# A change to a kernel

A Trainium2 kernel in raw Bass. Each change is traced through the code before it is run; then its result is given, and at the end why.

## The inputs

From the reference program:

~~~python
kernel_name = 'mk_xattn_seq_d4_seqx_r8_04a61a'
~~~

The reference program's inputs, by name, type and shape:

~~~text
x: float32 [16, 128, 256]
ctx_2048: float32 [16, 128, 256]
mask_Bx1x2048_bf1: bool [16, 1, 256]
mask_1x1xSxS2_fc1: float32 [1, 1, 128, 128]
mask_Bx1xSxS2_ff1: float32 [16, 1, 128, 128]
L0_xattn_ln1_scale: float32 [256]
L0_xattn_ln1_offset: float32 [256]
L0_xattn_wq1: float32 [256, 2048]
L0_xattn_bq1: float32 [2048]
L0_xattn_wk1: float32 [256, 2048]
L0_xattn_bk1: float32 [2048]
L0_xattn_wv1: float32 [256, 2048]
L0_xattn_bv1: float32 [2048]
L0_xattn_wo1: float32 [2048, 256]
L0_xattn_bo1: float32 [256]
L0_xattn_bias_k1: float32 [1, 1, 16, 128]
L0_xattn_bias_v1: float32 [1, 1, 16, 128]
L0_xattn_ln2_scale: float32 [256]
L0_xattn_ln2_offset: float32 [256]
L0_xattn_wq2: float32 [256, 2048]
L0_xattn_bq2: float32 [2048]
L0_xattn_wk2: float32 [256, 2048]
L0_xattn_bk2: float32 [2048]
L0_xattn_wv2: float32 [256, 2048]
L0_xattn_bv2: float32 [2048]
L0_xattn_wo2: float32 [2048, 256]
L0_xattn_bo2: float32 [256]
L0_xattn_bias_k2: float32 [1, 1, 16, 128]
L0_xattn_bias_v2: float32 [1, 1, 16, 128]
L0_xattn_ln_mlp_scale: float32 [256]
L0_xattn_ln_mlp_offset: float32 [256]
L0_xattn_w_fc1: float32 [256, 1024]
L0_xattn_b_fc1: float32 [1024]
L0_xattn_w_fc2: float32 [1024, 256]
L0_xattn_b_fc2: float32 [256]
L1_xattn_Wq: float32 [128, 128]
L1_xattn_bq: float32 [128]
L1_xattn_Wk: float32 [128, 128]
L1_xattn_bk: float32 [128]
L1_xattn_Wv: float32 [128, 128]
L1_xattn_bv: float32 [128]
L2_xattn_ln1_s: float32 [256]
L2_xattn_ln1_b: float32 [256]
L2_xattn_w_qkv: float32 [256, 768]
L2_xattn_b_qkv: float32 [768]
L2_xattn_w_ao: float32 [256, 256]
L2_xattn_b_ao: float32 [256]
L2_xattn_ln2_s: float32 [256]
L2_xattn_ln2_b: float32 [256]
L2_xattn_w_q: float32 [256, 256]
L2_xattn_b_q: float32 [256]
L2_xattn_w_kv: float32 [256, 512]
L2_xattn_b_kv: float32 [512]
L2_xattn_w_co: float32 [256, 256]
L2_xattn_b_co: float32 [256]
L2_xattn_ln3_s: float32 [256]
L2_xattn_ln3_b: float32 [256]
L2_xattn_w1: float32 [256, 1024]
L2_xattn_b1: float32 [1024]
L2_xattn_w2: float32 [1024, 256]
L2_xattn_b2: float32 [256]
L3_xattn_Wq: float32 [128, 128]
L3_xattn_Wk: float32 [128, 128]
L3_xattn_Wv: float32 [128, 128]
L3_xattn_Wo: float32 [128, 128]
L3_xattn_ln_q_g: float32 [128]
L3_xattn_ln_q_b: float32 [128]
L3_xattn_ln_kv_g: float32 [128]
L3_xattn_ln_kv_b: float32 [128]
L3_xattn_ffn_ln_g: float32 [128]
L3_xattn_ffn_ln_b: float32 [128]
L3_xattn_W1: float32 [128, 256]
L3_xattn_b1: float32 [256]
L3_xattn_W2: float32 [256, 128]
L3_xattn_b2: float32 [128]
~~~

## The kernel

This version passes the check below. Parts that the changes do not touch are left out, as marked.

~~~python
from contextlib import ExitStack
import numpy as np
import concourse.bass as bass
from concourse import mybir
from concourse.alu_op_type import AluOpType as ALU
F32 = mybir.dt.float32
F32R = mybir.dt.float32r
I32 = mybir.dt.int32
U8 = mybir.dt.uint8
ACT = mybir.ActivationFunctionType
X_AXIS = mybir.AxisListType.X
P = 128
B = 16
D = 256
DC = D // P
EPS = 1e-5
BANK = 512
H0 = 16
PAIRS = H0 // 2
GROUP = 4
GROUPS = B // GROUP
# ... lines 22 to 28 left out
ROUNDS = B // SLOTS
HN = 16
# ... lines 31 to 33 left out
PACK = 4
PACKS = HN // PACK
STEPS = HN // PACK
QUAD = P // PACK
UNITS = D // P
SHIFT = 3 * QUAD
HALF_HEADS = HN // 2
# ... lines 41 to 43 left out
        self.sums, self.mean_var, self.rstd, self.shifted, self.work = sums, mean_var, rstd, shifted, work
class FeedForward:
    def __init__(self, sem):
        self.chain = sem("ff_chain")
        self.rows_normed = sem("ff_rows_normed")
        self.turned = sem("ff_turned")
# ... lines 50 to 54 left out
class FeedForward3:
    def __init__(self, sem):
        self.chain = sem("ff3_chain")
        self.x_copied = sem("ff3_x_copied")
        self.turned = sem("ff3_turned")
        self.rows_normed = sem("ff3_rows_normed")
# ... lines 61 to 65 left out
class Masked:
    def __init__(self, sem, name):
# ... lines 68 to 72 left out
        self.rows_normed = sem(f"{name}_rows_normed")
        self.turned = sem(f"{name}_turned")
# ... lines 75 to 78 left out
        self.spread = sem(f"{name}_spread")
# ... lines 80 to 84 left out
        self.exp_ready = sem(f"{name}_exp_ready")
        self.probs_turned = sem(f"{name}_probs_turned")
        self.probs_copied = sem(f"{name}_probs_copied")
        self.sums = sem(f"{name}_sums")
        self.sums_copied = sem(f"{name}_sums_copied")
        self.sums_turned = sem(f"{name}_sums_turned")
# ... lines 91 to 95 left out
class Packed:
    def __init__(self, sem, name):
        self.prep_chain = [sem(f"{name}_prep_chain{k}") for k in range(2)]
# ... lines 99 to 107 left out
        self.q_low = sem(f"{name}_q_low")
        self.k_low = sem(f"{name}_k_low")
        self.spread = sem(f"{name}_spread")
# ... lines 111 to 114 left out
        self.max_turned = sem(f"{name}_max_turned")
        self.max_high = sem(f"{name}_max_high")
        self.max_low = sem(f"{name}_max_low")
        self.max_moved = sem(f"{name}_max_moved")
        self.shifted = sem(f"{name}_shifted")
        self.exp_ready = sem(f"{name}_exp_ready")
        self.sums = sem(f"{name}_sums")
        self.sums_copied = sem(f"{name}_sums_copied")
        self.sums_turned = sem(f"{name}_sums_turned")
        self.heads_taken = sem(f"{name}_heads_taken")
        self.result = sem(f"{name}_result")
        self.x_added = sem(f"{name}_x_added")
class Schedule:
    def __init__(self, turned, q, q_side, k, v):
# ... lines 129 to 134 stand in the diff
        self.engine, self.sem, self.base, self.steps = engine, sem, base, 0
    def mark(self, instruction):
        self.steps += 1
        instruction.then_inc(self.sem, 1)
    def join(self):
        self.engine.wait_ge(self.sem, self.base + self.steps)
    def link(self, instruction):
        self.mark(instruction)
        self.join()
NEWTON = 3 * 3
def inverse_root(dve, chain, out, var, shifted, work, guess=True, newton=range(NEWTON)):
    if guess:
        chain.link(dve.tensor_scalar(shifted, var, EPS, None, ALU.add))
        chain.link(dve.tensor_scalar(out.bitcast(I32), shifted.bitcast(I32), -0.5, 1597463007.0,
                                     ALU.mult, ALU.add))
    for k in newton:
        if k % 3 == 0:
            chain.link(dve.scalar_tensor_tensor(work, out, -0.5, out, ALU.mult, ALU.mult))
        elif k % 3 == 1:
            chain.link(dve.tensor_tensor(work, work, shifted, ALU.mult))
        else:
            chain.link(dve.scalar_tensor_tensor(out, work, 1.5, out, ALU.add, ALU.mult))
def row_statistics(dve, chain, rows, stats, idle):
# ... lines 158 to 161 left out
    dve.sem_inc(idle, 1)
# ... lines 163 to 197 left out
def after(engine, sem, count):
    if not isinstance(count, int) or count > 0:
        engine.wait_ge(sem, count)
# ... lines 201 to 203 left out
def program(nc, t, out, outer):
    def sem(name):
        return outer.enter_context(nc.semaphore(name))
    def sbuf(scope, name, shape, dtype=F32):
        return scope.enter_context(nc.sbuf_tensor(name, shape, dtype))
    bank = [outer.enter_context(nc.psum_tensor(f"bank{k}", [P, BANK], F32)) for k in range(8)]
    x = sbuf(outer, "x", [P, B, D])
    zero = sbuf(outer, "zero", [P, 1])
    ident = sbuf(outer, "ident", [P, P])
    norm_rows = sbuf(outer, "norm_rows", [P, SLOTS, D])
    stats = Statistics(
        sums=sbuf(outer, "stat_sums", [P, 4, 6]), mean_var=sbuf(outer, "mean_var", [P, 4, 2]),
        rstd=sbuf(outer, "rstd", [P, 4]), shifted=sbuf(outer, "stat_shifted", [P, 4]),
        work=sbuf(outer, "stat_work", [P, 4]))
# ... lines 218 to 253 left out
    with ExitStack() as scope1:
# ... lines 255 to 263 left out
        probs_t = [sbuf(scope1, f"probs_t{k}", [P, BANK]) for k in range(8)]
# ... lines 265 to 268 left out
        part_of_head = sbuf(scope1, "part_of_head", [P, PACK])
        wq_packed = sbuf(scope1, "wq_packed", [P, PACKS, PACK, QUAD])
        wk_packed = sbuf(scope1, "wk_packed", [P, PACKS, PACK, QUAD])
        q_packed = [sbuf(scope1, f"q_packed{u}", [P, PACKS, D], F32R) for u in range(SLOTS)]
        k_packed = [sbuf(scope1, f"k_packed{u}", [P, PACKS, D], F32R) for u in range(SLOTS)]
        keys_in = [sbuf(scope1, f"keys_in{u}", [P, D]) for u in range(SLOTS)]
        sums_copy = sbuf(scope1, "sums_copy", [P, PACKS, D])
# ... lines 276 to 305 left out
        with ExitStack() as scope_spread:
            q_spread = [sbuf(scope_spread, f"q_spread{u}", [P, HN, D], F32R) for u in range(SLOTS)]
# ... lines 308 to 325 left out
    idle = sem("idle")
# ... lines 327 to 336 left out
    rows_normed = sem("rows_normed")
# ... lines 338 to 351 left out
    exp_ready = sem("exp_ready")
# ... lines 353 to 361 left out
    later_loaded = sem("later_loaded")
    weights2_loaded = sem("weights2_loaded")
    attention2_loaded = sem("attention2_loaded")
    masks_ready = sem("masks_ready")
    masks_turned = sem("masks_turned")
    head_steps = sem("head_steps")
    setup_chain = sem("setup_chain")
    std_ready = sem("std_ready")
    out_stored = sem("out_stored")
    result_ready = sem("result_ready")
    ff = FeedForward(sem)
    ff3 = FeedForward3(sem)
    pk = Packed(sem, "pk")
# ... lines 375 to 380 stand in the diff
    pk.heads_copied = sem("pk_heads_copied")
    packed_ready = sem("packed_ready")
    score_bank = [bank[0], bank[1]]
    turn_bank = [bank[2], bank[3]]
    project_bank = [bank[0], bank[1]]
    wide_scores = [bank[2], bank[3]]
    wide_heads = [bank[4], bank[5]]
    wide_turned = bank[6]
    out_bank = bank[7]
    head_scores = [bank[0], bank[1], bank[2]]
    shifted_bank = [bank[3], bank[4]]
    sum_bank = bank[5][:, 0:D]
    spare = bank[5][:, D:2 * D]
# ... lines 394 to 444 left out
    def _(pe):
# ... lines 446 to 460 left out
        def turn_normed(layer, g):
            r = GROUPS * layer + g
            pe.wait_ge(rows_normed, GROUP * (r + 1))
# ... lines 464 to 476 left out
        def pairs(layer):
# ... lines 478 to 480 left out
            def project(gg, k, pair, piece):
                kind, half = piece // 2, piece % 2
                slot, n = k // GROUPS % 2, k % GROUPS
# ... lines 484 to 508 left out
            def window(g, k, pair, core, carry, following):
                gg = g + PAIRS * GROUPS * layer
                for b in range(GROUP):
                    ss = GROUP * gg + b
                    if core:
# ... lines 514 to 516 left out
                        if carry or layer or b >= 2:
                            pe.wait_ge(exp_ready, ss - 1)
# ... lines 519 to 544 left out
                    if b >= 2 and core or b < 2 and carry:
                        a = (b - 2) % GROUP
                        slot = (k if b >= 2 else k - 1) // GROUPS % 2
# ... lines 548 to 559 left out
        def feed_forward(which, weights_loaded):
            s = ff
            def turn(r):
                pe.wait_ge(s.rows_normed, SLOTS * (r + 1))
# ... lines 564 to 567 left out
                last.then_inc(s.turned, 1)
# ... lines 569 to 586 left out
            first = ROUNDS * which
# ... lines 588 to 593 left out
        def packed_window(third, prepare, finish, values, at):
            s = pk
            def window(b, u, core, carry, following, ahead, further, next_turn, ahead_turn):
                n = b + B * third
                def turn_maxima(m, half, source):
                    pe.wait_ge(s.max_ready, HN * m + HALF_HEADS * (half + 1))
# ... lines 600 to 609 left out
                def turn_sums(unit):
                    pe.wait_ge(s.sums_copied, PACKS * n)
                    if unit and third:
                        pe.wait_ge(s.heads_taken, UNITS * (n - 1) + 1)
                    elif following:
                        pe.wait_ge(s.k_low, 2 * (n + 1) + 1 + max(unit, third))
                    elif unit or third:
                        pe.wait_ge(s.x_added, n - 1)
                    elif core:
                        pe.wait_ge(s.v_ready, n + 1)
                    else:
                        pe.wait_ge(s.heads_taken, UNITS * (n - 1))
                    for g in range(PACKS):
                        last = pe.transpose(side[max(unit, third)][:, g * P:(g + 1) * P], sums_copy[:, g, unit * P:(unit + 1) * P],
                                            ident[:, :])
                    last.then_inc(s.sums_turned, 1)
                for j in range(HN):
                    if core:
                        if j % HALF_HEADS == 0:
                            pe.wait_ge(s.max_moved, 32 * (2 * n + j // HALF_HEADS + 1))
                        after(pe, s.exp_ready, HN * n + j - 1)
                        for c in range(UNITS):
                            last = pe.matmul(shifted_bank[j % 2][:, c * D:(c + 1) * D], k_packed[u][:, j // PACK, c * P:(c + 1) * P],
                                             q_spread[u][:, j, :], start=True, stop=True)
                        last.then_inc(s.shifted, 1)
# ... lines 635 to 642 stand in the diff
                                             q_spread[1 - u][:, j, unit * P:(unit + 1) * P], k_packed[1 - u][:, j // PACK, :],
                                             start=True, stop=True)
                        last.then_inc(s.scores, 1)
                    if j % PACK == 1 and (j > 1 and core or j == 1 and carry):
                        g = (j - 5) // PACK if j > 1 else PACKS - 1
                        v = vn[u] if j > 1 else vn[1 - u]
                        if g == 0:
                            pe.wait_ge(s.v_ready, n + 1)
                        pe.wait_ge(s.exp_ready, HN * n + j - 1)
                        after(pe, s.sums_copied, PACKS * n + j // PACK - 1)
                        if j == 5:
                            pe.wait_ge(s.max_low, 2 * n + 2)
                        if j == 9 and third and carry:
                            pe.wait_ge(s.heads_copied, n - B)
                        if j == 13 and following:
                            pe.wait_ge(s.max_low, 2 * (n + 1) + 1)
                        for c in range(UNITS):
                            for m in range(PACK):
                                last = pe.matmul(sum_bank[m * QUAD:(m + 1) * QUAD, :], v[:, c, PACK * g + m, :],
                                                 probs_t[(PACK * g + m) % 8][:, c * D:(c + 1) * D], start=c == 0, stop=c == UNITS - 1)
                        last.then_inc(s.sums, 1)
                    if core and j == MAXIMA_TURNED[1]:
                        if carry:
                            pe.wait_ge(s.sums_copied, PACKS * n)
# ... lines 667 to 673 left out
                    if following and j == MAXIMA_TURNED[0]:
                        if core:
                            pe.wait_ge(s.sums_copied, PACKS * n + 2)
                        turn_maxima(n + 1, 0, maxima[1 - u])
                    if ahead and j == at.q[0]:
# ... lines 679 to 682 left out
                        elif carry:
                            pe.wait_ge(s.heads_taken, UNITS * (n - 1) + 1)
# ... lines 685 to 695 left out
                    if following and j == at.v:
                        if ahead and not third:
                            pe.wait_ge(s.q_low, 2 * (n + 2) + 1)
                        elif carry:
                            pe.wait_ge(s.heads_taken, UNITS * n)
# ... lines 701 to 706 left out
                    if ahead and j == at.k[0]:
# ... lines 708 to 710 left out
                        elif not third:
                            pe.wait_ge(s.q_low, 2 * (n + 2) + 1)
                        project("k", 0, 0)
                    if ahead and j == at.k[1]:
                        pe.wait_ge(s.q_low, 2 * (n + 2) + (1 if third else 2))
                        project("k", 1, 1)
            over_steps(pe, window)
        def layer1():
# ... lines 719 to 727 left out
            def prepare(b, n, j, core, following, ahead):
                pass
            def finish(n, j, core, following):
                if j == 9:
                    pe.wait_ge(s.heads_taken, UNITS * n)
# ... lines 733 to 738 left out
        def layer2(cross):
            s = n2
            pe.wait_ge(attention2_loaded, loads2_count)
            def window(b, u, core, carry, following, ahead, further, next_turn, ahead_turn):
                n = b + B * cross
                for j in range(STEPS):
                    g = STEPS * n + j
                    turns = j >= 2 and core or j < 2 and carry
                    if core:
                        if j == 0:
                            pe.wait_ge(s.qk_ready, n + 1)
                        pe.wait_ge(s.spread, g + 1)
# ... lines 751 to 753 left out
                    if turns:
                        pe.wait_ge(s.exp_ready, g - 1)
# ... lines 756 to 814 left out
        def layer3():
            s = pk
            pe.wait_ge(packed_ready, 2)
            def prepare(b, n, j, core, following, ahead):
                if ahead and j == 1:
                    pe.wait_ge(s.placed, 2 * (b + 3))
                    if following:
                        pe.wait_ge(s.q_low, 2 * (n + 1) + 2)
                    for k in range(4):
                        last = pe.transpose(side[0][:, k * P:(k + 1) * P], placed_packed[:, k // 2, k % 2 * P:(k % 2 + 1) * P],
                                            ident[:, :])
                    last.then_inc(s.turned, 1)
                if ahead and j == 9:
                    pe.wait_ge(s.rows_normed, b + 3)
                    for k in range(4):
                        last = pe.transpose(side[0][:, k * P:(k + 1) * P], norm_packed[:, k // 2, k % 2 * P:(k % 2 + 1) * P],
                                            ident[:, :])
                    last.then_inc(s.turned_back, 1)
# ... lines 833 to 888 left out
    def _(act):
# ... lines 890 to 894 left out
        def split_normed(layer, g):
# ... lines 896 to 905 left out
            for c in range(DC):
                act.wait_ge(normed_ready, DC * r + c + 1)
                act.activation(normed_high[:, c, g * TOK:(g + 1) * TOK], normed[:, c, :], ACT.Copy).then_inc(normed_high_ready, 1)
# ... lines 909 to 915 left out
        def pairs(layer):
            def copy_keys(gg, k, h):
                slot, n = k // GROUPS % 2, k % GROUPS
# ... lines 919 to 922 left out
                act.activation(keys[:, h, :, 0:P], project_bank[h][:, :].rearrange("p (b k) -> p b k", b=GROUP), ACT.Identity,
                               bias=columns[slot][:, 1, h:h + 1]).then_inc(k_copied, 1)
            def window(g, k, pair, core, carry, following):
                gg = g + PAIRS * GROUPS * layer
                for b in range(GROUP):
# ... lines 928 to 934 left out
                    if core:
                        act.wait_ge(max_ready, ss + 1)
                        for h in range(2):
                            last = act.activation(probs0[:, b, h, :], wide_scores[b % 2][:, h * KEYS0:(h + 1) * KEYS0], ACT.Exp,
                                                  bias=neg_max0[:, b, h:h + 1], accum_out=sums0[:, b, h:h + 1])
                        last.then_inc(exp_ready, 1)
                    if turns:
                        slot = (k if b else k - 1) // GROUPS % 2
                        act.wait_ge(heads_ready, ss)
                        for h in range(2):
                            last = act.activation(heads_high[:, h, a, :], wide_heads[a % 2][:, h * P:(h + 1) * P], ACT.Identity,
                                                  bias=columns[slot][:, 3, h:h + 1])
# ... lines 947 to 950 left out
        def feed_forward(which, norm, function):
            s = ff
            def scale(r):
                act.wait_ge(s.turned, r + 1)
# ... lines 955 to 957 left out
            def gelus(r, more):
                for f in range(F0 // P):
                    act.wait_ge(s.up_ready, F0 // P // 2 * r + f // 2 + 1)
                    act.activation(hidden[:, f, :], bank[1 + f // 2][:, (f % 2) * D:(f % 2 + 1) * D], function,
                                   bias=b_up[:, which, f:f + 1]).then_inc(s.hidden_ready, 1)
                if more:
                    scale(r + 1)
            first = ROUNDS * which
            scale(first)
            with act.Fori(0, ROUNDS - 1) as i:
                gelus(first + i, True)
            gelus(first + ROUNDS - 1, False)
        def packed_window(third, prepare, finish, q_bias, k_bias, at):
            s = pk
            def high(name, m, half, slot):
                projected, target, bias, ready = ((s.q_projected, q_packed[slot], q_bias, s.q_high) if name == "q" else
                                                  (s.k_projected, k_packed[slot], k_bias, s.k_high))
                bank = at.q_side[half] if name == "q" else half
                act.wait_ge(projected, 2 * m + half + 1)
                if bias is None:
                    last = act.activation(target[0:SHIFT, 2 * half:2 * half + 2, :],
                                          side[bank][0:SHIFT, :].rearrange("p (g d) -> p g d", g=2), ACT.Copy)
                else:
                    for k in range(2):
                        g = 2 * half + k
                        last = act.activation(target[0:SHIFT, g, :], side[bank][0:SHIFT, k * D:(k + 1) * D], ACT.Identity,
                                              bias=bias[0:SHIFT, g:g + 1])
                last.then_inc(ready, 1)
            def window(b, u, core, carry, following, ahead, further, next_turn, ahead_turn):
                n = b + B * third
# ... lines 988 to 1004 stand in the diff
                        high("q", n + 2, 0, u)
                    if ahead and j == at.q[1] + 1:
                        high("q", n + 2, 1, u)
                    if ahead and j == at.k[0] + 1:
                        high("k", n + 2, 0, u)
            over_steps(act, window)
        def layer1():
            s = pk
            act.wait_ge(packed_ready, 1)
            def prepare(b, u, j):
                pass
            def finish(b, n, j):
                if j == 10:
                    act.wait_ge(s.result, n)
                    act.sem_inc(idle, 1)
                    act.activation(mean_t[:, ds(b - 1, 1), :].rearrange("p a d -> p (a d)"), side[1][:, 0:D], ACT.Copy)
                    act.activation(std_t[:, ds(b - 1, 1), :].rearrange("p a d -> p (a d)"), side[1][:, D:2 * D], ACT.Relu)\
                       .then_inc(s.x_added, 1)
            packed_window(0, prepare, finish, bq1, bias1[:, 1, :], SCHEDULE1)
            act.wait_ge(s.x_added, B)
            act.activation(std_t[:, :, :], std_t[:, :, :], ACT.Sqrt).then_inc(std_ready, 1)
        def layer2(cross):
            s = n2
            norm = 3 + cross
            def window(b, u, core, carry, following, ahead, further, next_turn, ahead_turn):
                n = b + B * cross
                for j in range(STEPS):
                    g = STEPS * n + j
                    turns = j >= 2 and core or j < 2 and carry
                    if following and j == 1:
                        act.wait_ge(s.projected, n + 2)
                        for c in range(DC):
                            act.activation(qn[1 - u][:, c * P:(c + 1) * P], aux[1][:, c * P:(c + 1) * P], ACT.Identity,
                                           bias=b_q2[:, cross, c:c + 1], scale=SCALE2)
# ... lines 1039 to 1042 left out
                    if turns:
                        act.wait_ge(s.probs_turned, g - 1)
                        after(act, s.sums, g - 3)
                        act.activation(probs_t[j % 2][:, :], turn_bank[0][:, :], ACT.Copy).then_inc(s.probs_copied, 1)
                    if carry and j == 3:
                        act.wait_ge(s.heads_turned, n)
                        act.activation(heads_t[0][:, :], aux[2][:, 0:D], ACT.Copy).then_inc(s.heads_copied, 1)
                    if j >= 1 and core or j == 0 and carry:
# ... lines 1051 to 1055 left out
                        last.then_inc(s.exp_ready, 1)
                    if turns:
                        act.wait_ge(s.sums, g - 1)
                        act.activation(sums_copy[:, (j - 2) % STEPS, 0:P], step_sums[j % 2][:, 0:P], ACT.Copy).then_inc(s.sums_copied, 1)
                    if ahead and j == 3:
                        act.wait_ge(s.turned, n + 3)
                        for c in range(DC):
                            last = act.activation(rows_t[u][:, c, :], aux[0][:, c * P:(c + 1) * P], ACT.Identity,
                                                  bias=norm_offset[:, norm, c:c + 1], scale=norm_scale[:, norm, c:c + 1])
# ... lines 1065 to 1068 left out
        def layer3():
            s = pk
            def prepare(b, u, j):
                if j == 10:
                    act.wait_ge(s.turned_back, b + 3)
                    act.sem_inc(idle, 1)
                    act.activation(x[:, ds(b + 2, 1), :].rearrange("p a d -> p (a d)"), side[0][:, 0:D], ACT.Identity,
                                   bias=ln3[:, 1:2], scale=ln3[:, 0:1])
                    act.activation(keys_in[u][:, :], side[0][:, D:2 * D], ACT.Identity,
                                   bias=ln3[:, 3:4], scale=ln3[:, 2:3]).then_inc(s.in_ready, 1)
            def finish(b, n, j):
                if j == 8:
                    act.wait_ge(s.heads_turned, b)
                    act.activation(heads_t[0][:, :], spare[:, :], ACT.Copy).then_inc(s.heads_copied, 1)
            packed_window(1, prepare, finish, None, None, SCHEDULE3)
        def feed_forward3():
            s = ff3
            def copy(i):
                after(act, s.turned, i)
                act.sem_inc(idle, 1)
                act.activation(rows3[:, :, :], x[:, ds(SLOTS * i, SLOTS), :], ACT.Copy).then_inc(s.x_copied, 1)
            def hidden_layer(i, more):
# ... lines 1091 to 1093 left out
                act.activation(hidden3_in[:, :], bank[1][:, :], ACT.Identity, bias=ln3[:, 5:6], scale=ln3[:, 4:5]).then_inc(s.in_ready, 1)
                for f in range(2):
                    act.wait_ge(s.up_ready, 2 * i + f + 1)
                    act.activation(hidden3[:, f, :], bank[2 + f][:, :], ACT.Gelu, bias=b3_up[:, f:f + 1]).then_inc(s.hidden_ready, 1)
            act.wait_ge(pk.x_added, 2 * B)
# ... lines 1099 to 1113 left out
    def _(dve):
# ... lines 1115 to 1122 left out
        def norm_two(chain, i, sem_ready):
# ... lines 1124 to 1126 left out
            dve.sem_inc(idle, 1)
# ... lines 1128 to 1136 left out
        NORM_TWO = 2 * SLOTS + 11
# ... lines 1138 to 1158 left out
        def norm_and_split(layer):
# ... lines 1160 to 1170 left out
            dve.wait_ge(rows_normed, B * (layer + 1))
            Chain(dve, split_chain, NORM_GROUP * GROUPS * (layer + 1) + layer).link(
                dve.tensor_tensor(x[:, :, :], x[:, :, :], row_bias[:, layer:layer + 1, :].broadcast_to([P, B, D]), ALU.add))
        def pairs(layer):
            def copy_queries(gg, k, h):
                slot = k // GROUPS % 2
# ... lines 1177 to 1179 left out
            def copy_values(gg, k, half):
                slot = k // GROUPS % 2
                dve.wait_ge(v_ready, 2 * gg + half + 1)
                dve.tensor_tensor(v0[k % 2][:, 2 * half:2 * half + 2, :], project_bank[half][:, :].rearrange("p (b d) -> p b d", b=2),
                                  value_bias[slot][:, :, :].broadcast_to([P, 2, D]), ALU.add).then_inc(v_copied, 1)
            def window(g, k, pair, core, carry, following):
                gg = g + PAIRS * GROUPS * layer
                for b in range(GROUP):
                    ss = GROUP * gg + b
                    if core:
# ... lines 1190 to 1193 left out
                        dve.wait_ge(exp_ready, ss + 1)
# ... lines 1195 to 1203 left out
                    if b > 0 and core or b == 0 and carry:
                        a, slot = (b - 1) % GROUP, (k if b else k - 1) // GROUPS % 2
# ... lines 1206 to 1211 left out
                    if b == 3 and core or b == 1 and carry:
                        done = 2 * gg + b // 2
                        n, half = (k if b == 3 else k - 1) % GROUPS, 1 - b // 2
                        rows = x[:, GROUP * n + 2 * half:GROUP * n + 2 * half + 2, :]
                        dve.wait_ge(out_ready, done)
                        dve.wait_ge(x_added, done - 8 + ADD_CREDIT)
                        dve.tensor_tensor(rows, rows, out_bank[:, :].rearrange("p (b d) -> p b d", b=2), ALU.add).then_inc(x_added, 1)
# ... lines 1219 to 1224 left out
        def feed_forward(which, bias):
            s = ff
            steps = NORM_TWO + 1
            first = ROUNDS * which
            def norm(i):
# ... lines 1230 to 1232 left out
                dve.sem_inc(idle, 1)
                norm_two(chain, i, s.rows_normed)
                dve.wait_ge(s.rows_normed, SLOTS * (r + 1))
                add_row_bias(chain, i, bias)
                chain.join()
            def add(i):
                dve.wait_ge(s.down_ready, first + i + 1)
# ... lines 1240 to 1247 left out
            dve.wait_ge(s.x_added, first + ROUNDS)
# ... lines 1249 to 1256 left out
        def packed_window(third, prepare, finish, values, q_bias, k_bias, at):
            s = pk
            def low(name, m, half, slot):
                high, target, bias, quad, ready = ((s.q_high, q_packed[slot], q_bias, 2, s.q_low) if name == "q" else
# ... lines 1261 to 1263 left out
                packs = slice(2 * half, 2 * half + 2)
# ... lines 1265 to 1273 left out
            def split_maxima(m, half, early):
                k = 2 * m + half + 1
                turned = spare[0:HALF_HEADS * UNITS, half * P:(half + 1) * P]
                if early:
                    dve.wait_ge(s.max_turned, k)
                    dve.tensor_copy(max_high[half][:, :], turned).then_inc(s.max_high, 1)
                else:
                    dve.wait_ge(s.max_high, k)
                    dve.tensor_tensor(max_low[half][:, :], turned, max_high[half][:, :].bitcast(F32), ALU.subtract).then_inc(s.max_low, 1)
            def window(b, u, core, carry, following, ahead, further, next_turn, ahead_turn):
                n = b + B * third
                for j in range(HN):
                    def split(early):
                        if core and j == MAXIMA_TURNED[1] + 1:
                            split_maxima(n, 1, early)
                        if following and j == MAXIMA_TURNED[0] + 1:
                            split_maxima(n + 1, 0, early)
                    split(True)
                    if following and j == 1:
                        low("k", n + 1, 1, 1 - u)
                    if carry:
# ... lines 1295 to 1306 stand in the diff
                        finish(b, n, j, False)
                    if ahead:
                        prepare(b + 2, n + 2, u, j, ahead_turn, following, False)
                    if ahead and j == at.q[0] + 2:
                        low("q", n + 2, 0, u)
                    if ahead and j == at.q[1] + 2:
                        low("q", n + 2, 1, u)
                    if following and j == at.q[1] + 2 - HN:
                        low("q", n + 1, 1, 1 - u)
                    if ahead and j == at.k[0] + 2:
                        low("k", n + 2, 0, u)
            over_steps(dve, window)
        def layer1():
            s = pk
# ... lines 1321 to 1344 left out
            dve.sem_inc(packed_ready, 1)
            KEYS, VALUES, HEADS = 4, 5, 8
            def keys_of(b, n, u, j, turn, following, early):
# ... lines 1348 to 1369 left out
                else:
                    chain.steps = 4
                    chain.join()
                    dve.tensor_scalar(keys_in[u][:, :], scratch1[:, :], key_mean[:, 0:1], None, ALU.add).then_inc(s.in_ready, 1)
            def values_of(b, n, u, step):
                chain = Chain(dve, s.values_chain, VALUES * n)
                v = scratch_values[:, :].rearrange("p (c d) -> p c d", c=2)
                if step == 1:
# ... lines 1378 to 1380 left out
                    dve.tensor_tensor(v, side[0][:, 0:D].rearrange("p (c d) -> p c d", c=2),
                                      bv1[:, :, :].broadcast_to([P, 2, P]), ALU.add).then_inc(s.v_taken, 1)
                if step in (2, 3):
# ... lines 1384 to 1386 left out
                    heads = v[:, c, :].rearrange("p (h e) -> p h e", h=HN)
# ... lines 1388 to 1395 left out
            def moments(b, n, j, early):
# ... lines 1397 to 1400 left out
                sums = side[unit][:, :].rearrange("p (h e) -> p h e", h=HN)
                mean, square = heads_out[unit][:, 0:P], heads_out[unit][:, P:2 * P]
                chain.steps = 4 * unit + (0, 1, 2, 4)[2 * (j % 2) + (not early)]
                if j % 2 == 0 and early:
                    dve.wait_ge(s.sums_turned, UNITS * (n - 1) + unit + 1)
# ... lines 1406 to 1419 left out
            n, mean, var, rstd, shifted, work = (row_sums[:, k, :] for k in range(6))
# ... lines 1421 to 1439 left out
        def layer2(cross):
# ... lines 1441 to 1447 left out
            def norm_row(n, b, u, j):
                chain = Chain(dve, s.norm_chain, NORM * n)
                row = x[:, ds(b, 1), :].rearrange("p a d -> p (a d)")
                if j == 0:
                    chain.mark(dve.bn_stats(stats.sums[:, 0, :], row))
                    chain.join()
                    dve.sem_inc(idle, 1)
# ... lines 1455 to 1459 left out
                elif j == 2:
                    chain.steps = 13
                    dve.tensor_scalar(norm_rows[:, u, :], row, stats.mean_var[:, 0, 0:1], stats.rstd[:, 0:1], ALU.subtract, ALU.mult)\
                       .then_inc(s.rows_normed, 1)
                    dve.wait_ge(s.rows_normed, n + 1)
                    chain.link(dve.tensor_tensor(row, row, row_bias[:, 3 + cross, :], ALU.add))
            def window(b, u, core, carry, following, ahead, further, next_turn, ahead_turn):
                n = b + B * cross
                mask = cross_mask[u] if cross else self_mask
                for j in range(STEPS):
# ... lines 1470 to 1475 left out
                    if core:
                        wide = [P, PACK, P]
                        after(dve, s.exp_ready, g - 1)
                        dve.wait_ge(s.scores, g + 1)
                        dve.tensor_tensor(scores_masked[j % 2][:, :].rearrange("p (h k) -> p h k", h=PACK),
                                          score_bank[j % 2][:, :].rearrange("p (h k) -> p h k", h=PACK),
                                          mask[:, 0:1, :].broadcast_to(wide), ALU.mult).then_inc(s.masked, 1)
                    if ahead:
                        norm_row(n + 2, b + 2, u, j)
                    if following and j == 2:
                        dve.wait_ge(s.values, n + 2)
                        after(dve, s.sums, STEPS * n)
                        dve.tensor_tensor(vn[1 - u][:, 0, :, 0:16], aux[0][:, 0:D].rearrange("p (h e) -> p h e", h=HN),
                                          b_v2[:, cross, :].rearrange("p (h e) -> p h e", h=HN), ALU.add).then_inc(s.v_ready, 1)
                    if carry and j == 2:
                        dve.wait_ge(s.sums_turned, n)
                        sums = aux[2][:, :].rearrange("p (h e) -> p h e", h=HN)
                        Chain(dve, s.heads_chain, n - 1).link(dve.reciprocal(inverse[:, 0, :].unsqueeze(2), sums[:, :, 16:17]))
                        weighted(0, heads_out[0][:, :], sums[:, :, 0:16]).then_inc(s.heads_taken, 1)
# ... lines 1495 to 1499 left out
                    if carry and j == 3:
                        dve.wait_ge(s.result, n)
                        row = x[:, ds(b - 1, 1), :].rearrange("p a d -> p (a d)")
                        dve.tensor_tensor(row, row, aux[2][:, D:2 * D], ALU.add).then_inc(s.x_added, 1)
            over_steps(dve, window)
            dve.wait_ge(s.x_added, B * (1 + cross))
        def norm_columns(chain, tiles, outs, sem_ready):
            row_statistics(dve, chain, tiles, stats, idle)
            for k, (tile, target) in enumerate(zip(tiles, outs)):
                ins = dve.tensor_scalar(target, tile, stats.mean_var[:, k, 0:1], stats.rstd[:, k:k + 1], ALU.subtract, ALU.mult)
                if k < len(tiles) - 1:
                    chain.mark(ins)
            ins.then_inc(sem_ready, 1)
            chain.join()
        def layer3():
            s = pk
            chain = setup
            pack_weights(chain, w3[:, 0, :], w3[:, 1, :])
            for u in range(SLOTS):
                chain.mark(dve.memset(vn[u][:, :, :, :], 0.0))
            chain.join()
            for u in range(SLOTS):
# ... lines 1522 to 1563 stand in the diff
                        if k < 3:
                            chain.mark(ins)
                        else:
                            ins.then_inc(s.rows_normed, 1)
            def values_of(b, n, u, step):
                if step > 1:
                    return
                dve.wait_ge(s.v_projected, n + 1)
                dve.tensor_copy(vn[u][:, :, :, 0:8], side[1][:, 0:D].rearrange("p (c h e) -> p c h e", c=2, h=HN)).then_inc(s.v_ready, 1)
            def heads_of(b, n, j, early):
                if j in (4, 6):
                    unit = (j - 4) // 2
                    chain = Chain(dve, s.heads_chain[1], HEADS * (b - 1))
                    sums = side[1][:, :].rearrange("p (h e) -> p h e", h=HN)
                    if early:
                        chain.steps = unit
                        dve.wait_ge(s.sums_turned, UNITS * (n - 1) + unit + 1)
                        chain.mark(dve.reciprocal(inverse[:, unit, :].unsqueeze(2), sums[:, :, 8:9]))
                    else:
                        chain.steps = unit + 1
                        chain.join()
                        weighted(unit, heads_out[unit][:, 0:P], sums[:, :, 0:8]).then_inc(s.heads_taken, 1)
                elif j == 10 and not early:
                    dve.wait_ge(s.result, n)
                    row = x[:, ds(b - 1, 1), :].rearrange("p a d -> p (a d)")
                    dve.tensor_tensor(row, row, side[1][:, 0:D], ALU.add).then_inc(s.x_added, 1)
            packed_window(1, inputs_of, heads_of, values_of, None, None, SCHEDULE3)
            dve.wait_ge(s.x_added, 2 * B)
        def feed_forward3():
            s = ff3
            steps = statistics_steps(4) + 3
            def norm(i):
                chain = Chain(dve, s.chain, steps * i)
                dve.wait_ge(s.turned, i + 1)
                after(dve, s.turned_back, i)
                dve.sem_inc(idle, 1)
                norm_columns(chain, [bank[0][:, k * P:(k + 1) * P] for k in range(4)],
                             [norm3[:, k // 2, k % 2 * P:(k % 2 + 1) * P] for k in range(4)], s.rows_normed)
                dve.wait_ge(s.rows_normed, i + 1)
                assert chain.steps == steps, (chain.steps, steps)
            def add(i):
                dve.wait_ge(s.down_ready, i + 1)
                dve.wait_ge(out_stored, 16 * (i + 1))
                dve.scalar_tensor_tensor(result[:, :, :], bank[4][:, :].rearrange("p (u d) -> p u d", u=SLOTS), b3_down[:, 0:1],
                                         x[:, ds(SLOTS * i, SLOTS), :], ALU.add, ALU.add).then_inc(result_ready, 1)
# ... lines 1609 to 1614 left out
        dve.sem_inc(x_added, ADD_CREDIT)
        dve.sem_inc(heads_split, GROUP)
# ... lines 1617 to 1627 left out
    def _(pool):
# ... lines 1629 to 1631 left out
        chain = Chain(pool, ident_ready)
        chain.link(pool.memset(zero[:, :], 0.0))
        chain.link(pool.memset(ident[:, :], 0.0))
        chain.link(pool.affine_select(out=ident[:, :], in_=ident[:, :], compare_op=ALU.not_equal, fill=1.0, base=0,
                                      pattern=[[-1, P]], channel_multiplier=1))
        pool.sem_inc(weights_split, 1)
        steps = 9
        for layer in range(2):
            with pool.Fori(0, PAIRS // 2) as i:
                for slot in range(2):
# ... lines 1642 to 1651 left out
                    chain.join()
                    pool.tensor_tensor(value_bias[slot][:, 0, :], pair_rows[:, 0, :], pair_rows[:, 1, :], ALU.subtract)\
                        .then_inc(weights_split, 1)
        pool.wait_ge(x_added, 8 * 2 * PAIRS + ADD_CREDIT)
        for size, target in ((8, head_of_8), (16, head_of_16)):
            n = P // size
            chain = Chain(pool, head_steps, 3 * (size // 16))
            chain.link(pool.memset(target[:, :], 1.0))
            chain.link(pool.affine_select(out=target[:, :], in_=target[:, :], compare_op=ALU.is_ge, fill=0.0, base=0,
                                          pattern=[[-size, n]], channel_multiplier=1))
            chain.link(pool.affine_select(out=target[:, :], in_=target[:, :], compare_op=ALU.is_ge, fill=0.0, base=size - 1,
                                          pattern=[[size, n]], channel_multiplier=-1))
        def spread_queries(third):
            s = pk
            def place(m, slot, turn):
                pool.wait_ge(s.loaded[slot], 16 * (ROUNDS + turn + 1))
                pool.sem_inc(idle, 1)
                pool.tensor_tensor(placed_packed[:, 0, :], x[:, ds(m, 1), :].rearrange("p a d -> p (a d)"),
                                   positions[:, :], ALU.add).then_inc(s.placed, 1)
# ... lines 1671 to 1691 stand in the diff
            def window(b, u, core, carry, following, ahead, further, next_turn, ahead_turn):
                n = b + B * cross
                mask = cross_mask[u] if cross else self_mask
                wide = [P, PACK, P]
                def spread(m):
                    c, first = m // 2, PACK * m % 8
                    pool.tensor_tensor(km[1 - u][:, m * BANK:(m + 1) * BANK].rearrange("p (h k) -> p h k", h=PACK),
                                       kn[1 - u][:, c * P:(c + 1) * P].unsqueeze(1).broadcast_to(wide),
                                       head_of_16[:, first:first + PACK].unsqueeze(2).broadcast_to(wide), ALU.mult)\
                        .then_inc(s.spread, 1)
                for j in range(STEPS):
                    if core:
                        pool.wait_ge(s.masked, STEPS * n + j + 1)
                        scores = scores_masked[j % 2][:, :].rearrange("p (h k) -> p h k", h=PACK)
                        pool.tensor_tensor(scores, scores, mask[:, 1:2, :].broadcast_to(wide), ALU.add).then_inc(s.mask_added, 1)
                    if following and j == 1:
                        pool.wait_ge(s.qk_ready, n + 2)
                        spread(0)
                    elif following and j == 2:
# ... lines 1711 to 1721 left out
    def _(sp):
# ... lines 1723 to 1742 left out
        sp.sem_inc(out_stored, 16)
# ... lines 1744 to 1798 left out
        def load_masked():
# ... lines 1800 to 1805 left out
            with sp.Fori(1, ROUNDS) as i:
                for u in range(SLOTS):
                    last = B + SLOTS * (i - 1) + u + 1
                    sp.wait_ge(n2.turned, last)
# ... lines 1810 to 1850 left out
~~~

## The check

Each version is built for the chip and then run in the instruction-level simulator with its race detector on. The run must end, and the outputs must be finite and agree with the reference within bounds. A version can fail by a data race, a semaphore race, a deadlock, NaN or inf, wrong values, a read of memory that it has not written, or a refusal by the build. The simulator fills memory that was never written with NaN and refuses most reads of bytes that still belong to an earlier tile.

## Change 1, to the kernel above

~~~diff
--- before.py
+++ after.py
@@ -129,6 +129,9 @@
         self.turned, self.q, self.q_side, self.k, self.v = turned, q, q_side, k, v
 SCHEDULE1 = Schedule(turned=(3, 3), q=(6, 11), q_side=(0, 1), k=(12, 15), v=9)
 SCHEDULE3 = Schedule(turned=(3, 5), q=(12, 14), q_side=(1, 0), k=(11, 15), v=7)
+PREP3 = 4 + 4 + 3
+RSTD_STEPS = 2 + 3 * 4
+SPREAD = 2
 MAXIMA_TURNED = (11, 3)
 class Chain:
     def __init__(self, engine, sem, base=0):
@@ -375,6 +378,7 @@
     n2 = Masked(sem, "n2")
     pk.placed = sem("pk_placed")
     pk.turned = sem("pk_turned")
+    pk.rstd_ready = sem("pk_rstd_ready")
     pk.rows_normed = sem("pk_rows_normed")
     pk.turned_back = sem("pk_turned_back")
     pk.heads_turned = sem("pk_heads_turned")
@@ -635,8 +639,8 @@
                     if following:
                         if j % HALF_HEADS == 0:
                             pe.wait_ge(s.k_low, 2 * (n + 1) + j // HALF_HEADS + 1)
-                        if j % PACK == 0:
-                            pe.wait_ge(s.spread, PACKS * (n + 1) + j // PACK + 1)
+                        if j % SPREAD == 0:
+                            pe.wait_ge(s.spread, HN // SPREAD * (n + 1) + j // SPREAD + 1)
                         after(pe, s.max_ready, HN * (n + 1) + j + 1 - scores_between(1 - u, j))
                         for unit in range(UNITS):
                             last = pe.matmul(head_scores[packed_scores(1 - u, j)][:, unit * D:(unit + 1) * D],
@@ -988,17 +992,19 @@
                 for j in range(HN):
                     if following and j == 0:
                         high("k", n + 1, 1, 1 - u)
+                    if j % PACK == 2 and (j > 2 and core or j == 2 and carry):
+                        g = (j - 6) // PACK if j > 2 else PACKS - 1
+                        act.wait_ge(s.sums, PACKS * n + j // PACK)
+                        if j == 6 and carry:
+                            act.wait_ge(s.sums_turned, UNITS * n)
+                        act.activation(sums_copy[:, g, :], sum_bank[:, :], ACT.Copy).then_inc(s.sums_copied, 1)
+                    if ahead:
+                        prepare(b, u, j)
                     if core:
                         act.wait_ge(s.shifted, HN * n + j + 1)
                         if j % PACK == 0:
                             after(act, s.sums, PACKS * n + j // PACK - 1)
                         act.activation(probs_t[j % 8][:, :], shifted_bank[j % 2][:, :], ACT.Exp, bias=zero[:, 0:1]).then_inc(s.exp_ready, 1)
-                    if j % PACK == 2 and (j > 2 and core or j == 2 and carry):
-                        g = (j - 6) // PACK if j > 2 else PACKS - 1
-                        act.wait_ge(s.sums, PACKS * n + j // PACK)
-                        act.activation(sums_copy[:, g, :], sum_bank[:, :], ACT.Copy).then_inc(s.sums_copied, 1)
-                    if ahead:
-                        prepare(b, u, j)
                     if carry:
                         finish(b, n, j)
                     if ahead and j == at.q[0] + 1:
@@ -1295,12 +1301,12 @@
                         finish(b, n, j, True)
                     if ahead:
                         prepare(b + 2, n + 2, u, j, ahead_turn, following, True)
+                    split(False)
                     if following:
                         dve.wait_ge(s.scores, HN * (n + 1) + j + 1)
                         dve.tensor_reduce(maxima[1 - u][:, j, :],
                                           head_scores[packed_scores(1 - u, j)][:, :].rearrange("p (a k) -> p a k", a=UNITS),
                                           X_AXIS, ALU.max, negate=True).then_inc(s.max_ready, 1)
-                    split(False)
                     if following and j > at.v:
                         values(b + 1, n + 1, 1 - u, j - at.v)
                     if carry:
@@ -1522,42 +1528,28 @@
                 chain.mark(dve.memset(vn[u][:, :, :, 8], 1.0))
             chain.join()
             dve.sem_inc(packed_ready, 1)
-            PREP, HEADS = 4 + 4 + 11 + 3, 2
+            PREP, HEADS = PREP3, 2
             tiles = [side[0][:, k * P:(k + 1) * P] for k in range(4)]
             targets = [norm_packed[:, k // 2, k % 2 * P:(k % 2 + 1) * P] for k in range(4)]
             def inputs_of(b, n, u, j, turn, following, early):
                 chain = Chain(dve, s.prep_chain[1], PREP * b)
-                def root(done, guess, newton):
-                    chain.steps = done
-                    chain.join()
-                    inverse_root(dve, chain, stats.rstd[:, :], stats.mean_var[:, :, 1], stats.shifted[:, :], stats.work[:, :],
-                                 guess, newton)
-                if j in (2, 3) and not early:
-                    if j == 2:
-                        if following:
-                            dve.wait_ge(s.prep_chain[1], PREP * b)
-                            dve.wait_ge(s.rows_normed, b)
-                        dve.wait_ge(s.turned, b + 1)
-                    for k in (2 * (j - 2), 2 * (j - 2) + 1):
+                if j == 2 and not early:
+                    if following:
+                        dve.wait_ge(s.prep_chain[1], PREP * b)
+                        dve.wait_ge(s.rows_normed, b)
+                    dve.wait_ge(s.turned, b + 1)
+                    for k in range(4):
                         chain.mark(dve.bn_stats(stats.sums[:, k, :], tiles[k]))
-                elif j == 4 and early:
+                elif j == 3 and early:
                     chain.steps = 4
                     chain.join()
                     dve.sem_inc(idle, 1)
                     for k in range(4):
                         chain.mark(dve.bn_aggr(stats.mean_var[:, k, :], stats.sums[:, k, :]))
-                elif j == 4:
-                    root(8, True, range(0))
-                elif j == 5 and early:
-                    root(10, False, range(0, 2))
-                elif j == 5:
-                    root(12, False, range(2, 4))
-                elif j == 6 and early:
-                    root(14, False, range(4, 6))
-                elif j == 6:
-                    root(16, False, range(6, NEWTON))
                 elif j in (7, 8) and not early:
-                    chain.steps = 19 + 2 * (j - 7)
+                    if j == 7:
+                        dve.wait_ge(s.rstd_ready, RSTD_STEPS * (b + 1))
+                    chain.steps = 8 + 2 * (j - 7)
                     for k in (2 * (j - 7), 2 * (j - 7) + 1):
                         ins = dve.tensor_scalar(targets[k], tiles[k], stats.mean_var[:, k, 0:1], stats.rstd[:, k:k + 1],
                                                 ALU.subtract, ALU.mult)
@@ -1671,21 +1663,52 @@
                 pool.tensor_tensor(placed_packed[:, 1, :], cn[slot][:, :], positions[:, :], ALU.add).then_inc(s.placed, 1)
             if third:
                 place(0, 0, 0)
+            def inverse_roots(m):
+                chain = Chain(pool, s.rstd_ready, RSTD_STEPS * m)
+                rstd, shifted, work = stats.rstd[:, :], stats.shifted[:, :], stats.work[:, :]
+                def step(instruction):
+                    chain.link(instruction)
+                    pool.sem_inc(idle, 1)
+                pool.wait_ge(s.prep_chain[1], PREP3 * m + 8)
+                pool.sem_inc(idle, 1)
+                step(pool.tensor_scalar(shifted, stats.mean_var[:, :, 1], EPS, None, ALU.add))
+                step(pool.tensor_scalar(rstd.bitcast(I32), shifted.bitcast(I32), -0.5, 1597463007.0, ALU.mult, ALU.add))
+                for _ in range(3):
+                    step(pool.tensor_tensor(work, rstd, rstd, ALU.mult))
+                    step(pool.tensor_tensor(work, work, shifted, ALU.mult))
+                    step(pool.tensor_scalar(work, work, -0.5, 1.5, ALU.mult, ALU.add))
+                    step(pool.tensor_tensor(rstd, rstd, work, ALU.mult))
             def window(b, u, core, carry, following, ahead, further, next_turn, ahead_turn):
                 n = b + B * third
-                if further and third:
-                    pool.wait_ge(s.turned, b + 3)
-                    place(b + 3, 1 - u, ahead_turn + u)
-                if ahead:
-                    for g in range(PACKS):
-                        if g % 2 == 0:
-                            pool.wait_ge(s.q_low, 2 * (n + 2) + g // 2 + 1)
+                def spread(m, slot, pack):
+                    pool.wait_ge(s.q_low, 2 * m + pack // 2 + 1)
+                    for first in range(PACK * pack, PACK * (pack + 1), SPREAD):
+                        heads = slice(first - PACK * pack, first - PACK * pack + SPREAD)
+                        wide = [P, SPREAD, D]
+                        pool.tensor_tensor(q_spread[slot][:, first:first + SPREAD, :],
+                                           q_packed[slot][:, pack:pack + 1, :].bitcast(F32).broadcast_to(wide),
+                                           part_of_head[:, heads].unsqueeze(2).broadcast_to(wide), ALU.mult).then_inc(s.spread, 1)
+                def spread_ahead(packs):
+                    for pack in packs:
                         if core:
-                            pool.wait_ge(s.shifted, HN * n + PACK * (g + 1))
-                        wide = [P, PACK, D]
-                        pool.tensor_tensor(q_spread[u][:, PACK * g:PACK * (g + 1), :],
-                                           q_packed[u][:, g:g + 1, :].bitcast(F32).broadcast_to(wide),
-                                           part_of_head[:, :].unsqueeze(2).broadcast_to(wide), ALU.mult).then_inc(s.spread, 1)
+                            pool.wait_ge(s.shifted, HN * n + PACK * (pack + 1))
+                        spread(n + 2, u, pack)
+                if third:
+                    if following:
+                        if carry:
+                            pool.wait_ge(s.shifted, HN * n)
+                        spread(n + 1, 1 - u, 2)
+                    if ahead:
+                        inverse_roots(b + 2)
+                    if following:
+                        spread(n + 1, 1 - u, 3)
+                    if further:
+                        pool.wait_ge(s.turned, b + 3)
+                        place(b + 3, 1 - u, ahead_turn + u)
+                    if ahead:
+                        spread_ahead((0, 1))
+                elif ahead:
+                    spread_ahead(range(PACKS))
             over_steps(pool, window)
         def layer2(cross):
             s = n2
~~~

### Trace

1. The hunks, in order.
- Constants: `PREP3` = 11, `RSTD_STEPS` = 14 and `SPREAD` = 2 appear.
- A semaphore `pk.rstd_ready` is added.
- PE waits for `s.spread` every 2 heads.
- ACT: the `sum_bank` (bank 5) copy and `prepare` move ahead of the exp, with a new wait on `sums_turned` at j == 6.
- DVE: `split(False)` moves ahead of the score reduction.
- DVE `inputs_of`: four bn_stats at j = 2, bn_aggr at j = 3; the root leaves DVE, and a `rstd_ready` wait stands at j = 7.
- Pool: `inverse_roots` writes `stats.rstd/shifted/work`; spreads go out two heads at a time, and layer 3 defers packs 2 and 3 to the next window.

2. Counts on `prep_chain[1]`. For row m the base is 11m: bn_stats give 1..4, bn_aggr gives 5..8, and the normalising ops start from `chain.steps = 8 + 2 * (j - 7)`, so they mark 9, 10 and 11; the fourth increments `rows_normed`. The total is 11. Pool waits `PREP3 * m + 8`, exactly the last bn_aggr. DVE cannot reach 9 before the roots, since it waits `RSTD_STEPS * (b + 1)` with b = m. Pool makes 2 + 3·4 = 14 links per row, so row 0 ends at 14, row 7 at 112 and row 15 at 224. Both ends agree.

3. Are the `stats` tiles reused safely between Pool and DVE? For row m+1, DVE at j = 2 waits `prep_chain >= PREP * b` and `rows_normed >= b` (b = m+1), so every read of `rstd` and `mean_var` for row m has ended. Pool writes `shifted` and `rstd` for m+1 only after the following bn_aggr. Pool's read of `mean_var` for row m ended before its 14th increment, which DVE waited for at j = 7. The first row skips the `following` waits but has no predecessor in this layer; layer 2's normalising op is waited on through `rows_normed`. The tiles are handed back and forth cleanly.

4. Does each Pool step see its predecessor? `step` calls `chain.link`, which waits for the increment. The Trainium skill's GPSIMD page warns that consecutive Pool instructions are no barrier across cores; here the wait is present, and every operand stays on its own partition. The arithmetic is y·y, ·shifted, ·(−0.5)+1.5, y·that: Newton's step. The int32 guess has the same scalars as DVE's `inverse_root`. All operands are SBUF [P,4], none in PSUM, and `shifted` is written before its bitcast read. The Trainium skill says the ordinary GPSIMD elementwise path computes in fp32, which suits the guess; it says nothing specific about an int32 `tensor_scalar` there, so a little doubt stays.

5. Spread counts. Each pack now makes two increments, 8 per n. Layer 1 makes 16·8 = 128 in order. In layer 3, b = −2 (n = 14) emits packs 0,1 of 16: 129..132. At b = −1, packs 2 then 3 of 16 give 133..136, then packs 0,1 of 17 give 137..140. PE scoring 16 at j = 0, 4, 8, 14 waits 129, 131, 133, 136, which are heads 0–1, 4–5, 8–9 and 14–15. At b = 14 `following` holds without `ahead`, so packs 2,3 of row 15 still go out. Slices: `first - PACK * pack` is 0 or 2, inside the four columns of `part_of_head`. The printed waiter matches; lines 1265 to 1273 are left out and are not relied on.

6. Overwriting `q_spread`. Deferred packs write slot 1−u for n+1; its last readers are the shifted matmuls of n−1, whose full count is 16n. `pool.wait_ge(s.shifted, HN * n)` under `carry` is exactly that. Packs 0,1 for n+2 in slot u wait 16n+4 and 16n+8. In window b = 0 `carry` is false, and heads 8–15 of slot 1−u, which the deferred packs write, have no reader from this layer yet.

7. Overwriting `q_packed`, which Pool now reads a window later. ACT writes half 1 of slot u for n+2 at j = 15 of window n. Pool read that half for n in window n−1; PE scores of n waited up to 8n+8 there, and ACT waits a later `q_projected` from PE. Ordered transitively. DVE `low` follows through `q_high`.

8. ACT's earlier copy into `sums_copy`. At j = 6 it writes g = 0, which PE's turns of row n−1 read at j = 3 and 5. Formerly exp j = 6 stood before the copy and waited for a later PE matmul; the new wait `sums_turned >= UNITS * n` covers both turns. Copies j = 10 and 14 and next j = 2 follow on ACT. At b = 0 no earlier row of the layer was turned.

9. Bank 5 holds `sum_bank` and `spare`, and the Trainium skill's PSUM page has two engines in one bank and quadrant collide even when both read. DVE's half 1 split at j = 4 follows a PE turn that waited `sums_copied >= 4n`; PE's j = 5 sums wait `max_low >= 2n+2` before ACT can copy at j = 6. Half 0 at j = 12 follows a turn after `sums_copied >= 4n+2`, and PE j = 13 waits its `max_low`. Moving `split(False)` does not leave that bracket. The `spare` copy at j = 8 is on ACT itself, and PE j = 9 waits `heads_copied`. PE's head turn into `spare` is left out, but an earlier copy only finishes sooner.

10. `max_low` and the DMA reading it: half 1 of n−1 was waited by PE through `max_moved` at j = 8 of window n−1, before the turn DVE now follows. Half 0 is covered by the wait at j = 0.

11. Can the new waits close a cycle? Pool pack 2 needs `q_low` from DVE j = 0 (14+2−16) and PE's previous window. The roots need DVE j = 3, which needs PE `turned` at j = 1, which needs `placed` from Pool's previous window. DVE j = 7 then needs Pool only up to the roots. PE j = 8 needs pack 2 and j = 12 needs pack 3, both past the roots by then. ACT j = 6 waits a PE j = 5 turn; that needs `heads_taken` from DVE j = 4 and exp up to j = 3. ACT j = 10 waits `turned_back`, needing DVE j = 8 and PE j = 9, which need exp up to j = 7. Pool's `place` waits `turned` b+3 from PE j = 1 of the same window. For b = −2 Pool waits 8 on `prep_chain`, reached at DVE j = 3. No edge points backward.

12. The four tiles in `side[0]`: reading all at j = 2 and again at j = 7 and 8 stays before PE's `turned_back` at j = 9, which waits `rows_normed`. `norm_packed` is rewritten only after `turned` of the new row, which PE issues after the previous `turned_back` transposes.

13. Weighing: no certain fault was found. The riskiest new access is Pool's deferred write to `q_spread`, closed by `pool.wait_ge(s.shifted, HN * n)`; next is the early `sums_copy` write, closed by `act.wait_ge(s.sums_turned, UNITS * n)`. Small residual doubt lies in Pool's int32 operation and left-out lines. The forecast is a pass.

Verdict before the run: it passes the check (chance of passing: 84 in 100).

### Result

The version passed the check.

## Why change 1 passed

A near version failed with a data race:

~~~text
RaceCondition: Single-core race (core 0)
WRITE(sums_copy) without proper synchronization with prior op READ(sums_copy) which is PE instruction #10790, but this WRITE is only synchronized with PE instructions through #10789.
Prior Instruction I-8330 :  PE Matmult wait:S[pk_heads_taken]>=R[PE_tmp_8327] out=[dt.float32@bank7_set:[[512, 128], [1, 128]]] in=[dt.float32@ident_set:[[128, 128], [1, 128]], dt.float32@sums_copy_set+128:[[1024, 128], [1, 128]]] start_tensor_calc=True stop_tensor_calc=True is_transpose=True tile_size=(128, 128) tile_position=(0, 0) 
[cut]
~~~

From that version to this one:

~~~diff
--- before.py
+++ after.py
@@ -996,4 +996,6 @@
                         g = (j - 6) // PACK if j > 2 else PACKS - 1
                         act.wait_ge(s.sums, PACKS * n + j // PACK)
+                        if j == 6 and carry:
+                            act.wait_ge(s.sums_turned, UNITS * n)
                         act.activation(sums_copy[:, g, :], sum_bank[:, :], ACT.Copy).then_inc(s.sums_copied, 1)
                     if ahead:
~~~

The easiest place to break is the rewrite of `sums_copy`. PE's `turn_sums` transposes row n−1's sums out of it, and ACT then writes row n's `g = 0` slice at j = 6.

Before the change ACT ran exp j = 6 first. That exp waits `s.shifted >= HN * n + 7`, a PE matmul issued at j = 6, so the earlier PE reads were ordered before the copy. The change moves the copy ahead of the exp, leaving `act.wait_ge(s.sums, PACKS * n + j // PACK)`, that is 4n + 1, met by the sums matmuls of PE's j = 5.

The near version shows that this is too early. Its WRITE was ordered only through #10789, while the READ was #10790, a transpose of `sums_copy_set+128` waiting on `pk_heads_taken`. That fits `turn_sums` with `unit` 1 in layer 3; that #10789 is the last j = 5 sums matmul is likely, since the call sites are left out.

The added `act.wait_ge(s.sums_turned, UNITS * n)` restores the order: two increments per row make 2n the end of both turns of row n−1. The rule, from the message and the code, is that an overwrite of what another engine reads needs a wait reaching the last reader. Pool's deferred `q_spread` writes have theirs in `pool.wait_ge(s.shifted, HN * n)`.

The trace in hindsight. The forecast was right. One clause is off: step 11 calls packs 2 and 3 "both past the roots", but Pool issues pack 2 ahead of `inverse_roots(b + 2)` and only pack 3 behind it; its conclusion that no cycle closes still holds. Step 8 decided it: it named the lost order through exp j = 6 and the wait that replaces it, and the near version's message confirms that this wait is needed. Step 13 ranked that access second, behind `q_spread`.

The positions j = 3 and 5 in step 8 come from `turned=(3, 5)` for layer 3; the calls to `turn_sums` are left out, and layer 1 has `(3, 3)`. Step 9 said that PE's head turn into `spare` is left out.

The result settles step 4's doubt about Pool's int32 guess for the build and the simulator only; a chip run is not run.

To carry over. When an instruction is moved ahead of another on the same engine, list what the overtaken instruction's wait had ordered, and check that the moved write still waits for the last reader of its buffer.
